# A change to a kernel

A Trainium2 kernel in Tile for eight cores. Each change is traced through the code before it is run; then its result is given, and at the end why.

## The inputs

From the reference program:

~~~python
kernel_name = 'mk_xattn_ffn_d1_seqx_r4_e2babb'
~~~

The reference program's inputs, by name, type and shape, before any split over the cores:

~~~text
x: bfloat16 [8, 512, 256]
ctx_1024: bfloat16 [8, 1601, 256]
L0_xattn_Wq: bfloat16 [256, 256]
L0_xattn_Wk: bfloat16 [256, 256]
L0_xattn_Wv: bfloat16 [256, 256]
L0_xattn_Wo: bfloat16 [256, 256]
L0_ffn_gate_w: bfloat16 [16, 256]
L0_ffn_Wg: bfloat16 [16, 512, 256]
L0_ffn_Wu: bfloat16 [16, 512, 256]
L0_ffn_Wd: bfloat16 [16, 256, 512]
L0_ffn_Ws_g: bfloat16 [512, 256]
L0_ffn_Ws_u: bfloat16 [512, 256]
L0_ffn_Ws_d: bfloat16 [256, 512]
~~~

## The kernel

This version passes the check below.

~~~python
import ml_dtypes
import numpy as np
import concourse.bass as bass
import concourse.tile as tile
from concourse import mybir
from concourse.libnrt import CoreAddress, get_dma_mask_from_physical, logical_to_physical_core_id
BF = mybir.dt.bfloat16
F16 = mybir.dt.float16
F32 = mybir.dt.float32
ALU = mybir.AluOpType
ACTF = mybir.ActivationFunctionType
AX = mybir.AxisListType
L, D, S, H, E, FF = 512, 256, 1601, 16, 16, 512
NS = 13
CAP = 64
CHS = [(0, 256), (256, 128), (384, 128)]
def input_shard_spec():
    ax = ("core_a", "core_b", "hbm")
    return {"x": (ax, None, None), "ctx_1024": (ax, None, None)}
def _consts(nc):
    p = np.arange(128)
    bf = np.zeros((128, 128 + 64 + 128 + 128), np.float32)
    bf[:, 0:128] = np.eye(128)
    bf[:, 128:192] = np.arange(1, 65)[None]
    bf[:, 192:320] = (p[:, None] <= p[None, :])
    bf[:, 320:448] = 1.0
    f = np.zeros((128, 128 + 8 + 32), np.float32)
    f[:, 0:128] = np.eye(128)
    f[:, 128] = np.where((p // 16) % 2 == 1, -1.0, 0.0)
    f[:, 136:168] = np.stack([p < 64, p >= 64], -1)[:, None, None, :].repeat(8, 1).repeat(2, 2).reshape(128, 32)
    return (nc.inline_tensor(bf.astype(ml_dtypes.bfloat16), name="cbf"),
            nc.inline_tensor(f, name="cf32"))
def kernel(tc, ins, outs):
    nc = tc.nc
    x, ctx = ins["x"], ins["ctx_1024"]
    out = outs[0]
    cbf_d, cf_d = _consts(nc)
    from contextlib import ExitStack
    es = ExitStack()
    with es:
        per = es.enter_context(tc.tile_pool(name="per", bufs=1))
        wk = es.enter_context(tc.tile_pool(name="wk", bufs=2))
        att_es = ExitStack()
        att = att_es.enter_context(tc.tile_pool(name="att", bufs=1))
        xr = per.tile([128, 4, D], BF, name="xr")
        xv = x[0].rearrange("(t p) d -> p t d", p=128)
        nc.scalar.dma_start(out=xr[:, 0:2, :], in_=xv[:, 0:2, :])
        nc.scalar.dma_start(out=xr[:, 2:4, :], in_=xv[:, 2:4, :])
        cbf = per.tile([128, 448], BF, name="cbf")
        cf = per.tile([128, 168], F32, name="cf")
        mh = per.tile([128, 1], F32, name="mh")
        wn = {}
        nc.gpsimd.dma_start(out=cbf[:], in_=cbf_d[:, :])
        for nm in ("Wk", "Wq", "Wv"):
            wn[nm] = att.tile([128, 2, D], BF, name=f"{nm}n")
            nc.gpsimd.dma_start(out=wn[nm][:], in_=ins[f"L0_xattn_{nm}"].rearrange("(m p) d -> p m d", p=128))
            if nm == "Wk":
                nc.gpsimd.dma_start(out=cf[:], in_=cf_d[:, :])
        nc.gpsimd.memset(mh[:], -0.5)
        idb, iota1, tri, onesb = cbf[:, 0:128], cbf[:, 128:192], cbf[:, 192:320], cbf[:, 320:448]
        idf, mq, halfm = cf[:, 0:128], cf[:, 128:129], cf[:, 136:168]
        mhalf = mh[:]
        KC = [(0, 512), (512, 1024), (1024, 1536), (1536, S)]
        ctxT = [att.tile([128, 2, 512 if i < 3 else 80], BF, name=f"ctxT{i}") for i in range(4)]
        WkT = att.tile([128, 2, D], BF, name="WkT")
        WqT = att.tile([128, 2, D], BF, name="WqT")
        WvT = att.tile([128, 2, D], BF, name="WvT")
        gwT = per.tile([128, 2, E], BF, name="gwT")
        WsgT = per.tile([128, 2, FF], BF, name="WsgT")
        WsuT = per.tile([128, 2, FF], BF, name="WsuT")
        WsdT = per.tile([128, 4, D], BF, name="WsdT")
        wo_n = att.tile([128, 2, D], BF, name="wo_n")
        WgT = per.tile([128, 2, E * FF], BF, name="WgT")
        WuT = per.tile([128, 2, E * FF], BF, name="WuT")
        WdT = per.tile([128, 4, E * D], BF, name="WdT")
        tr = nc.sync.dma_start_transpose
        tr(out=ctxT[0][:], in_=ctx[0, 0:512, :])
        tr(out=ctxT[1][:], in_=ctx[0, 512:1024, :])
        tr(out=ctxT[2][:], in_=ctx[0, 1024:1536, :])
        tr(out=ctxT[3][:, :, 0:64], in_=ctx[0, 1536:1600, :])
        with nc.allow_non_contiguous_dma(reason="one context row into columns"):
            nc.gpsimd.dma_start(out=ctxT[3][:, :, 64:65],
                                in_=ctx[0, 1600:1601, :].rearrange("o (k p) -> p k o", p=128))
        nc.gpsimd.dma_start(out=wo_n[:], in_=ins["L0_xattn_Wo"].rearrange("(k p) c -> p k c", p=128))
        tr(out=gwT[:], in_=ins["L0_ffn_gate_w"][:, :])
        tr(out=WsgT[:], in_=ins["L0_ffn_Ws_g"][:, :])
        tr(out=WsuT[:], in_=ins["L0_ffn_Ws_u"][:, :])
        tr(out=WsdT[:], in_=ins["L0_ffn_Ws_d"][:, :])
        Wgf = ins["L0_ffn_Wg"].rearrange("e f d -> (e f) d")
        Wuf = ins["L0_ffn_Wu"].rearrange("e f d -> (e f) d")
        Wdf = ins["L0_ffn_Wd"].rearrange("e d f -> (e d) f")
        for i in range(8):
            a, b = i * 2 * FF, (i + 1) * 2 * FF
            tr(out=WgT[:, :, a:b], in_=Wgf[a:b, :])
            tr(out=WuT[:, :, a:b], in_=Wuf[a:b, :])
            a, b = i * 2 * D, (i + 1) * 2 * D
            tr(out=WdT[:, :, a:b], in_=Wdf[a:b, :])
        vt = [att.tile([128, 2, H, 32], BF, name=f"vt{i}") for i in range(7)]
        x1 = [per.tile([128, D], F32, name=f"x1_{i}") for i in range(4)]
        hnb = per.tile([128, 4, D], BF, name="hnb")
        hTh = [per.tile([128, 2, 128], BF, name=f"hTh{i}") for i in range(4)]
        gw32 = per.tile([128, 2, E], F32, name="gw32")
        gws = per.tile([128, E], F32, name="gws")
        psm = per.tile([128, 4, E], F32, name="psm")
        pTa = att.tile([E, 384], F32, name="pTa")
        pTb = att.tile([E, 128], F32, name="pTb")
        topa = att.tile([E, 64], F32, name="topa")
        topb = att.tile([E, 64], F32, name="topb")
        wrk = [att.tile([E, 384], F32, name=f"wrk{i}") for i in range(2)]
        thr = per.tile([E, 1], F32, name="thr")
        WoTd = per.tile([128, 4, D], BF, name="WoTd")
        wod = att.tile([128, 2, 4, 128], BF, name="wod")
        ones_c = att.tile([128, 1], BF, name="ones_c")
        nc.gpsimd.memset(ones_c[:], 1.0)
        vsum = {}
        def layernorm_stats(src, nt):
            st = wk.tile([128, nt, 6], F32, name="st", tag="st")
            mv = wk.tile([128, nt, 2], F32, name="mv", tag="mv")
            for t in range(nt):
                nc.vector.bn_stats(out=st[:, t, :], in_=src[:, t, :])
                nc.vector.bn_aggr(out=mv[:, t, :], in_=st[:, t, :])
            ve = wk.tile([128, nt], F32, name="ve", tag="ve")
            rs = wk.tile([128, nt], F32, name="rs", tag="rs")
            nc.vector.tensor_scalar(out=ve[:], in0=mv[:, :, 1], scalar1=1e-5, scalar2=None, op0=ALU.add)
            nc.gpsimd.tensor_tensor(out=rs[:], in0=ve[:], in1=mhalf.to_broadcast([128, nt]), op=ALU.pow)
            return mv, rs
        ET = mybir.EngineType
        ps_a = es.enter_context(tc.tile_pool(name="ps_a", bufs=2, space=bass.MemoryType.PSUM))
        ps_b = es.enter_context(tc.tile_pool(name="ps_b", bufs=1, space=bass.MemoryType.PSUM))
        ps_o = es.enter_context(tc.tile_pool(name="ps_o", bufs=1, space=bass.MemoryType.PSUM))
        ps_p = es.enter_context(tc.tile_pool(name="ps_p", bufs=1, space=bass.MemoryType.PSUM))
        rr = [0]
        def scbank(nm="sc"):
            rr[0] += 1
            if rr[0] % 3 == 0:
                return ps_b.tile([128, 2, 512], F32, name=nm, tag="scb")
            return ps_a.tile([128, 2, 512], F32, name=nm, tag="sca")
        with tc.tile_pool(name="pp", bufs=7) as pp, \
             tc.tile_pool(name="kq", bufs=1) as kq, \
             tc.tile_pool(name="oe", bufs=1) as oe, \
             tc.manual_schedule(engines={ET.PE, ET.Activation, ET.DVE, ET.Pool}):
            WkD = [att.tile([128, 2, 4, 2, 16], BF, name=f"WkD{g}") for g in range(4)]
            WqD = [att.tile([128, 2, 4, 2, 16], BF, name=f"WqD{g}") for g in range(4)]
            def dup(dst, srcT, g, eng):
                for k in range(2):
                    v = srcT[:, k, 64 * g:64 * g + 64].rearrange("d (h c) -> d h c", c=16)
                    eng.tensor_copy(out=dst[g][:, k], in_=v.unsqueeze(2).to_broadcast([128, 4, 2, 16]))
            def pbank(big, nm):
                if big:
                    return scbank(nm)[:, 0, :]
                t = ps_p.tile([128, 512], F32, name=nm, tag="pp")
                return t[:, :]
            kts = {}
            qts = {}
            def kproj(g, ci, big=False, act=False):
                n = KC[ci][1] - KC[ci][0]
                ps = pbank(big, "kps")[:, 0:n]
                for k in range(2):
                    nc.tensor.matmul(ps, lhsT=WkD[g][:, k], rhs=ctxT[ci][:, k, 0:n], start=(k == 0), stop=(k == 1))
                kt = kq.tile([128, n], F16, name=f"kt{ci}", tag=f"kt{g}_{ci}")
                if act:
                    nc.scalar.copy(out=kt[:], in_=ps)
                else:
                    nc.vector.tensor_copy(out=kt[:], in_=ps)
                kts[g, ci] = kt
            xnT = [att.tile([128, 2, 2, ln], BF, name=f"xnT{c}") for c, (_, ln) in enumerate(CHS)]
            lnst = {}
            def ln1_s(c):
                a, ln = CHS[c]
                lnst[c] = layernorm_stats(xr[:, a // 128:(a + ln) // 128, :], ln // 128)
            def ln1_t(c, t, act=False):
                a, ln = CHS[c]
                mv, rs = lnst[c]
                xn = wk.tile([128, D], F32, name="xn", tag="xn")
                nc.vector.tensor_scalar(out=xn[:], in0=xr[:, a // 128 + t, :], scalar1=mv[:, t, 0:1],
                                        scalar2=rs[:, t:t + 1], op0=ALU.subtract, op1=ALU.mult)
                tp = pbank(act, "xtp")
                for k in range(2):
                    nc.tensor.transpose(tp[:, 128 * k:128 * k + 128], xn[:, 128 * k:128 * k + 128], idf)
                tv = tp[:, 0:256].rearrange("d (k t) -> d k t", k=2)
                sl = slice(t * 128, (t + 1) * 128)
                if act:
                    nc.scalar.copy(out=xnT[c][:, 0, :, sl], in_=tv)
                else:
                    nc.vector.tensor_copy(out=xnT[c][:, 0, :, sl], in_=tv)
                nc.vector.tensor_sub(out=xnT[c][:, 1, :, sl], in0=tv, in1=xnT[c][:, 0, :, sl])
            def qproj(g, c, big=False):
                n = CHS[c][1]
                ps = pbank(big, "qps")[:, 0:n]
                m = 0
                for k in range(2):
                    for hl in range(2):
                        nc.tensor.matmul(ps, lhsT=WqD[g][:, k], rhs=xnT[c][:, hl, k, :], start=(m == 0), stop=(m == 3))
                        m += 1
                hi = wk.tile([128, 512], F16, name="qhi", tag="qhi")
                nc.vector.tensor_copy(out=hi[:, 0:n], in_=ps)
                qt = kq.tile([128, n], F16, name="qt", tag=f"qt{g}_{c}")
                nc.vector.scalar_tensor_tensor(out=qt[:], in0=hi[:, 0:n], scalar=mq, in1=ps, op0=ALU.mult, op1=ALU.add)
                qts[g, c] = qt
            def vproj(i, big=False, act=False):
                ps = pbank(big, "vps")
                n = 128 if i < 6 else 65
                ng = 2 if i < 6 else 1
                for a in range(ng):
                    s = 2 * i + a
                    for k in range(2):
                        nc.tensor.matmul(ps[0:n, 256 * a:256 * a + 256],
                                         lhsT=ctxT[s // 4][:, k, (s % 4) * 128:(s % 4) * 128 + n], rhs=WvT[:, k, :],
                                         start=(k == 0), stop=(k == 1))
                psv = ps[0:n, 0:256 * ng].rearrange("s (a h c) -> s a h c", a=ng, h=H)
                if act:
                    nc.scalar.copy(out=vt[i][0:n, 0:ng, :, 0:16], in_=psv)
                else:
                    nc.vector.tensor_copy(out=vt[i][0:n, 0:ng, :, 0:16], in_=psv)
                nc.vector.tensor_sub(out=vt[i][0:n, 0:ng, :, 16:32], in0=psv, in1=vt[i][0:n, 0:ng, :, 0:16])
            def vs_item(*gs):
                ps = pbank(False, "vsps")
                for i, g in enumerate(gs):
                    for s in range(NS):
                        m = 128 if s < 12 else 65
                        nc.tensor.matmul(ps[:, i:i + 1], lhsT=vt[s // 2][0:m, s % 2, 4 * g:4 * g + 4, :], rhs=ones_c[0:m, :],
                                         start=(s == 0), stop=(s == 12))
                vsum_t = att.tile([128, len(gs)], F32, name=f"vsum{gs[0]}")
                nc.vector.tensor_copy(out=vsum_t[:], in_=ps[:, 0:len(gs)])
                for i, g in enumerate(gs):
                    vsum[g] = vsum_t[:, i:i + 1]
            def prep_wo():
                for k in range(2):
                    src = wo_n[:, k, :].rearrange("o (g h c) -> o g h c", g=4, h=4)
                    dst = wod[:, k, :, :].rearrange("o g (h r c) -> o g h r c", h=4, r=2)
                    for r in range(2):
                        nc.gpsimd.tensor_copy(out=dst[:, :, :, r, :], in_=src)
            def wo_tr():
                t = ps_p.tile([128, 4, 256], BF, name="wotp", tag="pp")
                for g in range(4):
                    for k in range(2):
                        nc.tensor.transpose(t[:, g, 128 * k:128 * k + 128], wod[:, k, g, :], idb)
                nc.vector.tensor_scalar(out=WoTd[:], in0=t[:], scalar1=0.5, scalar2=None, op0=ALU.mult)
            def kq_item(g):
                ps = pbank(False, "kqps")
                for k in range(2):
                    nc.tensor.matmul(ps[:, 256:321], lhsT=WkD[g][:, k], rhs=ctxT[3][:, k, 0:65], start=(k == 0), stop=(k == 1))
                m = 0
                for k in range(2):
                    for hl in range(2):
                        nc.tensor.matmul(ps[:, 0:256], lhsT=WqD[g][:, k], rhs=xnT[0][:, hl, k, :], start=(m == 0), stop=(m == 3))
                        m += 1
                hi = wk.tile([128, 512], F16, name="qhi", tag="qhi")
                nc.vector.tensor_copy(out=hi[:, 0:256], in_=ps[:, 0:256])
                qt = kq.tile([128, 256], F16, name="qt", tag=f"qt{g}_0")
                nc.vector.scalar_tensor_tensor(out=qt[:], in0=hi[:, 0:256], scalar=mq, in1=ps[:, 0:256], op0=ALU.mult, op1=ALU.add)
                kt = kq.tile([128, 65], F16, name="kt3", tag=f"kt{g}_3")
                nc.vector.tensor_copy(out=kt[:], in_=ps[:, 256:321])
                qts[g, 0] = qt
                kts[g, 3] = kt
            def qall(c):
                ps = pbank(False, "qaps")
                for g in range(4):
                    m = 0
                    for k in range(2):
                        for hl in range(2):
                            nc.tensor.matmul(ps[:, 128 * g:128 * g + 128], lhsT=WqD[g][:, k], rhs=xnT[c][:, hl, k, :],
                                             start=(m == 0), stop=(m == 3))
                            m += 1
                hi = wk.tile([128, 512], F16, name="qhi", tag="qhi")
                nc.vector.tensor_copy(out=hi[:], in_=ps)
                qt = kq.tile([128, 512], F16, name="qta", tag=f"qta{c}")
                nc.vector.scalar_tensor_tensor(out=qt[:], in0=hi[:], scalar=mq, in1=ps, op0=ALU.mult, op1=ALU.add)
                for g in range(4):
                    qts[g, c] = qt[:, 128 * g:128 * g + 128]
            ohl = {}
            pend = []
            def units(c):
                ln = CHS[c][1]
                per_u = 512 // ln
                sl = list(range(NS - 1))
                gr = [sl[i:i + per_u] for i in range(0, NS - 1, per_u)]
                return [(g, c, ln, sp) for g in range(4) for sp in gr]
            ots = {}
            def issue_av():
                (g, c, ln, sp), pts = pend.pop(0)
                if (g, c) not in ots:
                    ots[g, c] = ps_o.tile([128, 512], F32, name="ot", tag="o")
                ot = ots[g, c]
                for s, hp in pts:
                    m = 128 if s < 12 else 65
                    for j in range(4):
                        nc.tensor.matmul(ot[32 * j:32 * j + 32, 0:ln], lhsT=vt[s // 2][0:m, s % 2, 4 * g + j, :],
                                         rhs=hp[j], start=(s == 0), stop=(s == 12), skip_group_check=True)
                if sp[-1] == 11:
                    oh = oe.tile([128, ln], BF, name=f"oh{g}", tag=f"oh{g}{ln}")
                    ol = oe.tile([128, ln], BF, name=f"ol{g}", tag=f"ol{g}{ln}")
                    nc.vector.tensor_scalar(out=oh[:], in0=ot[:, 0:ln], scalar1=vsum[g], scalar2=None, op0=ALU.add)
                    nc.vector.scalar_tensor_tensor(out=ol[:], in0=ot[:, 0:ln], scalar=vsum[g], in1=oh[:],
                                                   op0=ALU.add, op1=ALU.subtract)
                    ohl[g, c] = (oh, ol)
            def run_unit(u, items, lag):
                g, c, ln, sp = u
                qt = qts[g, c]
                sets = [sp] + ([[12]] if sp[-1] == 11 else [])
                byh = {}
                for p2 in range(2):
                    for ss in sets:
                        m = 128 if ss[0] < 12 else 65
                        ns = len(ss)
                        sc = scbank()
                        for ai, s in enumerate(ss):
                            for hh in range(2):
                                j = 2 * p2 + hh
                                nc.tensor.matmul(sc[0:m, hh, ai * ln:(ai + 1) * ln],
                                                 lhsT=kts[g, s // 4][32 * j:32 * j + 32, (s % 4) * 128:(s % 4) * 128 + m],
                                                 rhs=qt[32 * j:32 * j + 32, :], start=True, stop=True,
                                                 tile_position=(32 * j, 0))
                        if m == 128:
                            pt = pp.tile([128, 2, 512], F16, name="pt", tag="pt")
                        else:
                            pt = oe.tile([128, 2, ln], F16, name="ptt", tag=f"ptt{p2}{ln}")
                        nc.scalar.activation(out=pt[0:m, :, 0:ns * ln], in_=sc[0:m, :, 0:ns * ln], func=ACTF.Tanh, scale=0.125)
                        for ai, s in enumerate(ss):
                            for hh in range(2):
                                byh[s, 2 * p2 + hh] = pt[0:m, hh, ai * ln:(ai + 1) * ln]
                pts = [(s, [byh[s, j] for j in range(4)]) for ss in sets for s in ss]
                pend.append((u, pts))
                while len(pend) > lag:
                    issue_av()
                for fn in items:
                    fn()
            def gw_item():
                ps = pbank(False, "gwps")
                for k in range(2):
                    nc.tensor.matmul(ps[:, 0:E], lhsT=onesb, rhs=gwT[:, k, :], start=(k == 0), stop=(k == 1))
                nc.vector.tensor_copy(out=gws[:], in_=ps[:, 0:E])
                nc.vector.tensor_copy(out=gw32[:], in_=gwT[:])
            def post_a(c, t):
                a = CHS[c][0]
                ps = pbank(False, "x1ps")
                n = 0
                for i in range(2):
                    for g in range(4):
                        nc.tensor.matmul(ps[:, 0:D], lhsT=ohl[g, c][i][:, t * 128:(t + 1) * 128],
                                         rhs=WoTd[:, g, :], start=(n == 0), stop=(n == 7))
                        n += 1
                tt = a // 128 + t
                nc.vector.tensor_add(out=x1[tt][:], in0=ps[:, 0:D], in1=xr[:, tt, :])
            hns = {}
            def post_n(tt):
                st = wk.tile([128, 6], F32, name="st2", tag="st2")
                mv = wk.tile([128, 2], F32, name="mv2", tag="mv2")
                nc.vector.bn_stats(out=st[:], in_=x1[tt][:])
                nc.vector.bn_aggr(out=mv[:], in_=st[:])
                ve = wk.tile([128, 1], F32, name="ve2", tag="ve2")
                rs = wk.tile([128, 1], F32, name="rs2", tag="rs2")
                tm = wk.tile([128, E], F32, name="tm2", tag="tm2")
                nc.vector.tensor_scalar(out=ve[:], in0=mv[:, 1:2], scalar1=1e-5, scalar2=None, op0=ALU.add)
                nc.gpsimd.tensor_tensor(out=rs[:], in0=ve[:], in1=mhalf, op=ALU.pow)
                nc.vector.tensor_scalar(out=tm[:], in0=gws[:], scalar1=mv[:, 0:1], scalar2=None, op0=ALU.mult)
                hns[tt] = (mv, rs, tm)
            xts = {}
            def post_t(tt):
                tp = pbank(False, "xtp2")
                for k in range(2):
                    nc.tensor.transpose(tp[:, 128 * k:128 * k + 128], x1[tt][:, 128 * k:128 * k + 128], idf)
                xt = wk.tile([128, 2, 128], F32, name="xt32", tag="xn")
                nc.vector.tensor_copy(out=xt[:], in_=tp[:, 0:256].rearrange("d (k t) -> d k t", k=2))
                xts[tt] = xt
            def post_hn(tt):
                mv, rs, tm = hns[tt]
                nc.gpsimd.tensor_scalar(out=hnb[:, tt, :], in0=x1[tt][:], scalar1=mv[:, 0:1],
                                        scalar2=rs[:], op0=ALU.subtract, op1=ALU.mult)
            def post_h(tt, act=False):
                tp = ps_p.tile([128, 2, 512], BF, name="htp", tag="pp")
                for k in range(2):
                    nc.tensor.transpose(tp[:, 0, 128 * k:128 * k + 128], hnb[:, tt, 128 * k:128 * k + 128], idb)
                tv = tp[:, 0, 0:256].rearrange("d (k t) -> d k t", k=2)
                if act:
                    nc.scalar.copy(out=hTh[tt][:], in_=tv)
                else:
                    nc.vector.tensor_copy(out=hTh[tt][:], in_=tv)
            zs = {}
            def post_c1(tts):
                nt = len(tts)
                lgp = pbank(False, "lg")
                for i, tt in enumerate(tts):
                    for k in range(2):
                        nc.tensor.matmul(lgp[:, i * E:(i + 1) * E], lhsT=xts[tt][:, k, :], rhs=gw32[:, k, :],
                                         start=(k == 0), stop=(k == 1))
                z = wk.tile([128, nt, E], F32, name="z", tag=f"z{nt}")
                mx = wk.tile([128, nt], F32, name="mx", tag=f"mx{nt}")
                for i, tt in enumerate(tts):
                    nc.vector.tensor_sub(out=z[:, i], in0=lgp[:, i * E:(i + 1) * E], in1=hns[tt][2][:])
                nc.vector.reduce_max(out=mx[:], in_=z[:], axis=AX.X)
                for i, tt in enumerate(tts):
                    nc.vector.tensor_scalar(out=z[:, i], in0=z[:, i], scalar1=mx[:, i:i + 1], scalar2=hns[tt][1][:],
                                            op0=ALU.subtract, op1=ALU.mult)
                zs[tts[0]] = z
            def post_c2(tts):
                nt = len(tts)
                z = zs[tts[0]]
                sa = wk.tile([128, 2, nt, E], F32, name="sa", tag=f"sa{nt}")
                nc.scalar.activation(out=sa[:, 1], in_=z[:], func=ACTF.Sigmoid, scale=-1.0)
                nc.scalar.activation(out=sa[:, 0], in_=z[:], func=ACTF.Sigmoid)
                ri = wk.tile([128, nt, E], F32, name="ri", tag=f"ri{nt}")
                nc.vector.reciprocal(out=ri[:], in_=sa[:, 1])
                ee = wk.tile([128, nt, E], F32, name="ee", tag=f"ee{nt}")
                nc.vector.tensor_mul(out=ee[:], in0=sa[:, 0], in1=ri[:])
                s8 = wk.tile([128, nt, 16], F32, name="s8", tag=f"s8{nt}")
                nc.vector.tensor_add(out=s8[:, :, 0:8], in0=ee[:, :, 0:8], in1=ee[:, :, 8:16])
                for (o, n, d) in ((0, 4, 8), (8, 2, 12), (12, 1, 14)):
                    v = s8[:, :, o:o + 2 * n].rearrange("p t (n two) -> p t n two", two=2)
                    nc.vector.tensor_add(out=s8[:, :, d:d + n], in0=v[:, :, :, 0], in1=v[:, :, :, 1])
                nc.vector.reciprocal(out=s8[:, :, 15], in_=s8[:, :, 14])
                nc.vector.tensor_mul(out=psm[:, tts[0]:tts[0] + nt, :], in0=ee[:],
                                     in1=s8[:, :, 15:16].to_broadcast([128, nt, E]))
            def post_d(tts, dst, off):
                nt = len(tts)
                pt = pbank(False, "ptp")
                for i, tt in enumerate(tts):
                    nc.tensor.transpose(pt[0:E, 128 * i:128 * i + 128], psm[:, tt, :], idf)
                nc.vector.tensor_copy(out=dst[:, off:off + 128 * nt], in_=pt[0:E, 0:128 * nt])
            cur = {}
            def sort_round(r, src, n, top):
                c_ = src[:, 0:n] if r == 0 else cur["v"]
                nc.vector.max(out=top[:, 8 * r:8 * r + 8], in_=c_)
                if r < 7:
                    nx = wrk[r % 2][:, 0:n]
                    nc.vector.match_replace(out=nx, in_to_replace=top[:, 8 * r:8 * r + 8], in_values=c_, imm_value=-1.0)
                    cur["v"] = nx
            def wtrans(nm, dst, dd):
                tp = ps_a.tile([128, 2, 1024], BF, name="wtp", tag="sca") if rr[0] % 3 != 2 else ps_b.tile([128, 2, 1024], BF, name="wtp", tag="scb")
                rr[0] += 1
                tv = tp[:, 0, 0:512].rearrange("d (k c) -> d k c", k=2)
                for k in range(2):
                    for m in range(2):
                        nc.tensor.transpose(tv[:, k, 128 * m:128 * m + 128], wn[nm][:, m, 128 * k:128 * k + 128], idb)
                if dd is not None:
                    for k in range(2):
                        nc.vector.tensor_copy(out=dd[0][:, k], in_=tv[:, k, 0:64].rearrange("d (h c) -> d h c", c=16)
                                              .unsqueeze(2).to_broadcast([128, 4, 2, 16]))
                nc.scalar.copy(out=dst[:], in_=tv)
            warm = wod[:, 0].rearrange("p a b -> p (a b)")
            nc.vector.memset(warm, 0.0)
            wps_ = pbank(True, "wrm")
            for _ in range(6):
                nc.tensor.matmul(wps_, lhsT=warm[:, 0:128], rhs=warm, start=True, stop=True)
            ln1_s(0)
            wtrans("Wk", WkT, WkD)
            ln1_t(0, 0, True)
            ln1_t(0, 1, True)
            wtrans("Wq", WqT, WqD)
            kproj(0, 0, True, True)
            qproj(0, 0, True)
            wtrans("Wv", WvT, None)
            kproj(0, 1, True, True)
            vproj(0, True, True)
            kproj(0, 2, True, True)
            kproj(0, 3, True, True)
            vproj(1, True, True)
            vproj(2, True, True)
            for g in range(1, 4):
                dup(WkD, WkT, g, nc.gpsimd)
                dup(WqD, WqT, g, nc.gpsimd)
            prep_wo()
            P = lambda f, *a: (lambda: f(*a))
            V, K, Q, LS, LT, VS, WO = (lambda i: P(vproj, i)), (lambda g, ci: P(kproj, g, ci)), (lambda g, c: P(qproj, g, c)), \
                (lambda c: P(ln1_s, c)), (lambda c, t: P(ln1_t, c, t)), (lambda *g: P(vs_item, *g)), (lambda: P(wo_tr))
            KQ, QA = (lambda g: P(kq_item, g)), (lambda c: P(qall, c))
            SR = lambda r: P(sort_round, r, pTa, 384, topa)
            plan = {
                0: [V(3)], 1: [KQ(1)], 2: [V(4)], 3: [K(1, 0)], 4: [V(5)], 5: [V(6)], 6: [VS(0), K(1, 1)], 7: [K(1, 2)],
                8: [VS(1, 2, 3)], 9: [KQ(2)], 10: [K(2, 0)], 11: [K(2, 1)], 12: [WO()], 13: [K(2, 2)], 14: [LS(1)],
                15: [KQ(3)], 16: [K(3, 0)], 17: [K(3, 1)], 18: [LT(1, 0)], 19: [K(3, 2)], 21: [QA(1)],
                22: [P(gw_item)], 25: [P(post_a, 0, 0), P(post_n, 0)], 26: [P(post_a, 0, 1), P(post_n, 1)],
                27: [P(post_t, 0), P(post_hn, 0)], 28: [P(post_t, 1), P(post_hn, 1)],
                29: [P(post_c1, (0, 1))], 30: [P(post_c2, (0, 1)), LS(2)], 31: [P(post_h, 0)], 32: [LT(2, 0)], 33: [QA(2)],
                34: [P(post_h, 1)], 35: [P(post_d, (0, 1), pTa, 0)], 37: [P(post_a, 1, 0), P(post_n, 2)], 38: [P(post_t, 2), P(post_hn, 2)],
                39: [P(post_c1, (2,))], 40: [P(post_c2, (2,))], 41: [P(post_h, 2)], 42: [P(post_d, (2,), pTa, 256)],
                44: [SR(0), SR(1)], 45: [SR(2), SR(3)], 46: [SR(4), SR(5)], 47: [SR(6), SR(7)],
            }
            allu = [u for c in range(3) for u in units(c)]
            for i, u in enumerate(allu):
                run_unit(u, plan.get(i, []), 2 if i < len(allu) - 2 else 1)
            issue_av()
            acc = ps_b.tile([128, 2, 512], F32, name="acc", tag="scb")
            def sgu(t):
                w = ps_a.tile([128, 2, 512], F32, name="sgu", tag="sca")
                for i, wt in enumerate((WsgT, WsuT)):
                    for k in range(2):
                        nc.tensor.matmul(w[:, i, :], lhsT=hTh[t][:, k, :], rhs=wt[:, k, :], start=(k == 0), stop=(k == 1))
                return w
            spare = {2: (xr[:].rearrange("p a b -> p (a b)").rearrange("p (a b) -> p a b", a=2), WsgT),
                     3: (WoTd[:].rearrange("p a b -> p (a b)").rearrange("p (a b) -> p a b", a=2), WsuT)}
            def smid(t, w):
                if t < 2:
                    gu = pp.tile([128, 2, 512], BF, name="sgu2", tag="pt")
                    hh = pp.tile([128, 512], BF, name="shh", tag="pt")
                    guv, hv = gu[:], hh[:]
                else:
                    guv, hv = spare[t][0], spare[t][1][:, 0, :]
                nc.scalar.activation(out=guv[:, 0, :], in_=w[:, 0, :], func=ACTF.Gelu)
                nc.scalar.copy(out=guv[:, 1, :], in_=w[:, 1, :])
                nc.gpsimd.tensor_tensor(out=hv, in0=guv[:, 1, :], in1=guv[:, 0, :], op=ALU.mult)
                return hv
            def str_(t, hh):
                hp = ps_o.tile([128, 4, 128], BF, name="shp", tag="o")
                for f in range(4):
                    nc.tensor.transpose(hp[:, f, :], hh[:, 128 * f:128 * f + 128], idb)
                if t < 2:
                    hT = pp.tile([128, 4, 128], BF, name="shT", tag="pt")
                    hv = hT[:]
                else:
                    hv = spare[t][1][:, 1, :].rearrange("p (a b) -> p a b", a=4)
                nc.scalar.copy(out=hv, in_=hp[:])
                return hv
            def sdn(t, hT):
                for f in range(4):
                    nc.tensor.matmul(acc[:, t // 2, (t % 2) * 256:(t % 2) * 256 + 256], lhsT=hT[:, f, :], rhs=WsdT[:, f, :],
                                     start=(f == 0 and t % 2 == 0), stop=False, skip_group_check=True)
            post_a(2, 0)
            post_n(3)
            post_t(3)
            w0 = sgu(0)
            post_c1((3,))
            post_hn(3)
            post_c2((3,))
            w1 = sgu(1)
            post_d((3,), pTb, 0)
            for r in range(8):
                sort_round(r, pTb, 128, topb)
            mg = att.tile([E, 64], F32, name="mg")
            nc.vector.tensor_max(out=mg[:], in0=topa[:], in1=topb[:, ::-1])
            nc.vector.tensor_reduce(out=thr[:], in_=mg[:], axis=AX.X, op=ALU.min)
            h0 = smid(0, w0)
            h1 = smid(1, w1)
            post_h(3, True)
            t0_ = str_(0, h0)
            w2 = sgu(2)
            t1_ = str_(1, h1)
            w3 = sgu(3)
            sdn(0, t0_)
            sdn(1, t1_)
            h2 = smid(2, w2)
            h3 = smid(3, w3)
            psp = per.tile([128, 4, 2, E], BF, name="psp")
            nc.gpsimd.tensor_copy(out=psp[:, :, 0, :], in_=psm[:])
            nc.gpsimd.tensor_sub(out=psp[:, :, 1, :], in0=psm[:], in1=psp[:, :, 0, :])
            thp = ps_p.tile([128, 512], F32, name="thp", tag="pp")
            nc.tensor.transpose(thp[:, 0:E], thr[:].to_broadcast([E, 128]), idf[0:E, 0:E])
            m2 = per.tile([128, 4, 2, E], BF, name="m2")
            thb = thp[:, 0:E].unsqueeze(1).to_broadcast([128, 4, E])
            nc.vector.tensor_tensor(out=m2[:, :, 0, :], in0=psm[:], in1=thb, op=ALU.is_gt)
            nc.vector.tensor_tensor(out=m2[:, :, 1, :], in0=psm[:], in1=thb, op=ALU.is_equal)
            cps = ps_p.tile([128, 512], F32, name="cps", tag="pp")
            for t in range(4):
                nc.tensor.matmul(cps[:, 128:144], lhsT=onesb, rhs=m2[:, t, 0, :], start=(t == 0), stop=(t == 3))
            for t in range(4):
                o = cps[:, 32 * t:32 * t + 32]
                for t2 in range(t + 1):
                    nc.tensor.matmul(o, lhsT=(tri if t2 == t else onesb), rhs=m2[:, t2], start=(t2 == 0), stop=(t2 == t))
            ng = per.tile([128, E], F32, name="ng")
            nc.vector.tensor_copy(out=ng[:], in_=cps[:, 128:144])
            cpv = cps[:, 0:128].rearrange("p (t a e) -> p t a e", t=4, a=2)
            s1 = per.tile([128, 4, E], F32, name="s1")
            s2 = per.tile([128, 4, E], F32, name="s2")
            slot = per.tile([128, 4, E], BF, name="slot")
            nc.vector.tensor_add(out=s2[:], in0=cpv[:, :, 1, :], in1=ng[:].unsqueeze(1).to_broadcast([128, 4, E]))
            nc.vector.tensor_mul(out=s1[:], in0=cpv[:, :, 0, :], in1=m2[:, :, 0, :])
            nc.vector.tensor_mul(out=s2[:], in0=s2[:], in1=m2[:, :, 1, :])
            nc.vector.tensor_add(out=slot[:], in0=s1[:], in1=s2[:])
            t2_ = str_(2, h2)
            sdn(2, t2_)
            t3_ = str_(3, h3)
            sdn(3, t3_)
        att_es.close()
        ex = es.enter_context(tc.tile_pool(name="ex", bufs=1))
        ex2 = es.enter_context(tc.tile_pool(name="ex2", bufs=2))
        xtT = ex.tile([128, 2, E * CAP], BF, name="xtT")
        cmbT = [ex.tile([128, L], BF, name=f"cmbT{i}") for i in range(8)]
        wcol = ex.tile([128, 8], F32, name="wcol")
        mine = [ex.tile([128, D], BF, name=f"mine{t}") for t in range(4)]
        every = [ex.tile([128, 8, D], BF, name=f"every{t}") for t in range(4)]
        for t in range(4):
            nc.gpsimd.memset(every[t][:], 0.0)
        oneh = [[ex.tile([128, 8, CAP], BF, name=f"oneh{t}{hf}") for hf in range(2)] for t in range(4)]
        with tc.manual_schedule(engines={ET.PE, ET.Activation, ET.DVE, ET.Pool}):
            def dispatch(hf):
                w = ps_a.tile([128, 2, 512], F32, name="xtp", tag="sca")
                for k in range(2):
                    for t in range(4):
                        nc.tensor.matmul(w[:, k, :], lhsT=hnb[:, t, 128 * k:128 * k + 128], rhs=oneh[t][hf][:],
                                         start=(t == 0), stop=(t == 3))
                    nc.scalar.copy(out=xtT[:, k, 512 * hf:512 * hf + 512], in_=w[:, k, :])
            for hf in range(2):
                for t in range(4):
                    nc.vector.tensor_tensor(out=oneh[t][hf][:], in0=iota1.unsqueeze(1).to_broadcast([128, 8, CAP]),
                                            in1=slot[:, t, 8 * hf:8 * hf + 8].unsqueeze(2).to_broadcast([128, 8, CAP]),
                                            op=ALU.is_equal)
            gus, hTs, ews = {}, {}, {}
            def GU(pr):
                w = ps_a.tile([128, 2, 512], F32, name="gu", tag="sca")
                for i, wt in enumerate((WgT, WuT)):
                    for k in range(2):
                        for b in range(2):
                            e = 2 * pr + b
                            nc.tensor.matmul(w[64 * b:64 * b + 64, i, :], lhsT=xtT[:, k, e * CAP:(e + 1) * CAP],
                                             rhs=wt[:, k, e * FF:(e + 1) * FF], start=(k == 0), stop=(k == 1), skip_group_check=True)
                ge = ex2.tile([128, 512], BF, name="ge", tag="ge")
                nc.scalar.activation(out=ge[:], in_=w[:, 0, :], func=ACTF.Gelu)
                hh = ex2.tile([128, 512], BF, name="hh", tag="hh")
                nc.vector.tensor_mul(out=hh[:], in0=w[:, 1, :], in1=ge[:])
                gus[pr] = hh
            def T(pr):
                hp = ps_o.tile([128, 4, 128], BF, name="hp", tag="o")
                for f in range(4):
                    nc.tensor.transpose(hp[:, f, :], gus[pr][:, 128 * f:128 * f + 128], idb)
                hT = ex2.tile([128, 4, 128], BF, name="hT", tag="hT")
                nc.vector.tensor_copy(out=hT[:], in_=hp[:])
                hTs[pr] = hT
            def CT(pr):
                cp = ps_o.tile([128, 4, 128], BF, name="cp", tag="o")
                for t in range(4):
                    nc.tensor.transpose(cp[:, t, :], oneh[t][pr // 4][:, 2 * (pr % 4):2 * (pr % 4) + 2, :], idb)
                nc.scalar.copy(out=cmbT[pr][:], in_=cp[:].rearrange("p a b -> p (a b)"))
            def DN(pr):
                eo = ps_p.tile([128, 512], F32, name="eo", tag="pp")
                for f in range(4):
                    for b in range(2):
                        e = 2 * pr + b
                        nc.tensor.matmul(eo[64 * b:64 * b + 64, 0:D], lhsT=hTs[pr][:, f, 64 * b:64 * b + 64],
                                         rhs=WdT[:, f, e * D:(e + 1) * D], start=(f == 0), stop=(f == 3), skip_group_check=True)
                ew = ex2.tile([128, D], BF, name="ew", tag="ew")
                nc.scalar.activation(out=ew[:], in_=eo[:, 0:D], func=ACTF.Copy, scale=wcol[:, pr:pr + 1])
                ews[pr] = ew
            def CB(pr):
                for t in range(4):
                    nc.tensor.matmul(acc[:, t // 2, (t % 2) * 256:(t % 2) * 256 + 256], lhsT=cmbT[pr][:, t * 128:(t + 1) * 128],
                                     rhs=ews[pr][:], start=False, stop=(pr == 7), skip_group_check=True)
            def WC():
                wps = ps_p.tile([128, 512], F32, name="wps", tag="pp")
                for pr in range(8):
                    for t in range(4):
                        o = 2 * (pr % 4)
                        nc.tensor.matmul(wps[:, 4 * pr:4 * pr + 4], lhsT=oneh[t][pr // 4][:, o:o + 2, :],
                                         rhs=psp[:, t, :, 2 * pr:2 * pr + 2], start=(t == 0), stop=(t == 3))
                wm = ex.tile([128, 8, 4], F32, name="wm")
                nc.vector.tensor_mul(out=wm[:], in0=wps[:, 0:32].rearrange("p (a b) -> p a b", b=4),
                                     in1=halfm.rearrange("p (a b) -> p a b", b=4))
                nc.vector.reduce_sum(out=wcol[:], in_=wm[:], axis=AX.X)
            dispatch(0)
            CT(0)
            GU(0)
            dispatch(1)
            WC()
            GU(1)
            for pr in range(8):
                T(pr)
                if pr < 6:
                    GU(pr + 2)
                if pr < 7:
                    CT(pr + 1)
                else:
                    CB(6)
                DN(pr)
                if 0 < pr < 7:
                    CB(pr - 1)
            CB(7)
            for t in range(4):
                nc.vector.tensor_add(out=mine[t][:], in0=acc[:, t // 2, (t % 2) * 256:(t % 2) * 256 + 256], in1=x1[t][:])
        ov = out.rearrange("b (t p) d -> p b t d", p=128)
        with tc.collective(replica_groups=[list(range(8))], shared_outs=[every[t][:] for t in range(4)], sems=4) as cc:
            for arm in tc.SwitchCoreId([ET.Pool], n=128):
                r = arm.logical % 8
                node = arm.node_id_4
                phys = [logical_to_physical_core_id(arm.logical - r + i, node) for i in range(8)]
                masks = [get_dma_mask_from_physical(phys[i], phys[0]) for i in range(8)]
                root = CoreAddress.from_physical(phys[0])
                if r == 0:
                    cc.wait_entry_barrier(synchronizes=[])
                for t in range(4):
                    if r == 0:
                        cc.wait_inc(cc.sems[t], sum(bin(masks[i]).count("1") for i in range(1, 8)), acquire=[every[t][:]])
                    else:
                        cc.remote_dma(every[t][:, r, :], mine[t][:], remote_sem=cc.sems[t],
                                      pid=root.pnc, routing_id=root.rid, dma_engine_mask=masks[r])
        for t in range(4):
            nc.scalar.dma_start(out=ov[:, 0, t, :], in_=mine[t][:])
        for t in range(4):
            nc.sync.dma_start(out=ov[:, 1:8, t, :], in_=every[t][:, 1:8, :])
~~~

## The check

Each version is built for the chip and then run in the instruction-level simulator with its race detector on. The run must end, and the outputs must be finite and agree with the reference within bounds. A version can fail by a data race, a semaphore race, a deadlock, NaN or inf, wrong values, a read of memory that it has not written, or a refusal by the build. The simulator fills memory that was never written with NaN and refuses most reads of bytes that still belong to an earlier tile. Tile gives a tile its slot at its first write; tiles of one tag take their slots in the order in which the code first writes them, while other ready work may be reordered; a deadlock over slots is found when the kernel is built.

## Change 1, to the kernel above

~~~diff
--- before.py
+++ after.py
@@ -13,6 +13,7 @@
 L, D, S, H, E, FF = 512, 256, 1601, 16, 16, 512
 NS = 13
 CAP = 64
+FILL = 1
 CHS = [(0, 256), (256, 128), (384, 128)]
 def input_shard_spec():
     ax = ("core_a", "core_b", "hbm")
@@ -277,16 +278,26 @@
                 gr = [sl[i:i + per_u] for i in range(0, NS - 1, per_u)]
                 return [(g, c, ln, sp) for g in range(4) for sp in gr]
             ots = {}
-            def issue_av():
-                (g, c, ln, sp), pts = pend.pop(0)
+            def filler(ot, ln, n):
+                for _ in range(n):
+                    nc.tensor.matmul(ot[:, ln:2 * ln], lhsT=idb, rhs=cbf[:, 0:ln], start=False, stop=False,
+                                     skip_group_check=True)
+            def issue_av(part=None, fill=0):
+                (g, c, ln, sp), pts = pend[0]
                 if (g, c) not in ots:
                     ots[g, c] = ps_o.tile([128, 512], F32, name="ot", tag="o")
                 ot = ots[g, c]
-                for s, hp in pts:
+                hf = len(sp) // 2
+                for s, hp in (pts if part is None else pts[:hf] if part == 0 else pts[hf:]):
                     m = 128 if s < 12 else 65
                     for j in range(4):
                         nc.tensor.matmul(ot[32 * j:32 * j + 32, 0:ln], lhsT=vt[s // 2][0:m, s % 2, 4 * g + j, :],
                                          rhs=hp[j], start=(s == 0), stop=(s == 12), skip_group_check=True)
+                if fill:
+                    filler(ot, ln, fill)
+                if part == 0:
+                    return
+                pend.pop(0)
                 if sp[-1] == 11:
                     oh = oe.tile([128, ln], BF, name=f"oh{g}", tag=f"oh{g}{ln}")
                     ol = oe.tile([128, ln], BF, name=f"ol{g}", tag=f"ol{g}{ln}")
@@ -294,36 +305,56 @@
                     nc.vector.scalar_tensor_tensor(out=ol[:], in0=ot[:, 0:ln], scalar=vsum[g], in1=oh[:],
                                                    op0=ALU.add, op1=ALU.subtract)
                     ohl[g, c] = (oh, ol)
-            def run_unit(u, items, lag):
+            tails = {}
+            def qk(sc, g, c, j, s, bank, off, m):
+                ln = CHS[c][1]
+                nc.tensor.matmul(sc[0:m, bank, off:off + ln],
+                                 lhsT=kts[g, s // 4][32 * j:32 * j + 32, (s % 4) * 128:(s % 4) * 128 + m],
+                                 rhs=qts[g, c][32 * j:32 * j + 32, :], start=True, stop=True,
+                                 tile_position=(32 * j, 0))
+            def run_unit(u, ia, ib, lag, fill):
                 g, c, ln, sp = u
-                qt = qts[g, c]
-                sets = [sp] + ([[12]] if sp[-1] == 11 else [])
+                tail = sp[-1] == 11 and (g, c) not in tails
                 byh = {}
+                busy = len(pend) >= lag
                 for p2 in range(2):
-                    for ss in sets:
-                        m = 128 if ss[0] < 12 else 65
-                        ns = len(ss)
-                        sc = scbank()
-                        for ai, s in enumerate(ss):
+                    sc = scbank()
+                    for ai, s in enumerate(sp):
+                        for hh in range(2):
+                            qk(sc, g, c, 2 * p2 + hh, s, hh, ai * ln, 128)
+                    pt = pp.tile([128, 2, 512], F16, name="pt", tag="pt")
+                    nc.scalar.activation(out=pt[:], in_=sc[:], func=ACTF.Tanh, scale=0.125)
+                    for ai, s in enumerate(sp):
+                        for hh in range(2):
+                            byh[s, 2 * p2 + hh] = pt[:, hh, ai * ln:(ai + 1) * ln]
+                    if p2 == 0:
+                        if busy:
+                            issue_av(0, fill)
+                        for fn in ia:
+                            fn()
+                if tail:
+                    gs = (g,) if c == 0 else (g, g + 1)
+                    sc = scbank()
+                    pt = oe.tile([128, 2, 512], F16, name="ptt", tag="ptt")
+                    w = len(gs) * ln
+                for p2 in range(2):
+                    if tail:
+                        for i, gg in enumerate(gs):
                             for hh in range(2):
-                                j = 2 * p2 + hh
-                                nc.tensor.matmul(sc[0:m, hh, ai * ln:(ai + 1) * ln],
-                                                 lhsT=kts[g, s // 4][32 * j:32 * j + 32, (s % 4) * 128:(s % 4) * 128 + m],
-                                                 rhs=qt[32 * j:32 * j + 32, :], start=True, stop=True,
-                                                 tile_position=(32 * j, 0))
-                        if m == 128:
-                            pt = pp.tile([128, 2, 512], F16, name="pt", tag="pt")
-                        else:
-                            pt = oe.tile([128, 2, ln], F16, name="ptt", tag=f"ptt{p2}{ln}")
-                        nc.scalar.activation(out=pt[0:m, :, 0:ns * ln], in_=sc[0:m, :, 0:ns * ln], func=ACTF.Tanh, scale=0.125)
-                        for ai, s in enumerate(ss):
-                            for hh in range(2):
-                                byh[s, 2 * p2 + hh] = pt[0:m, hh, ai * ln:(ai + 1) * ln]
-                pts = [(s, [byh[s, j] for j in range(4)]) for ss in sets for s in ss]
+                                qk(sc, gg, c, 2 * p2 + hh, 12, hh, p2 * w + i * ln, 65)
+                    if p2 == 0 and busy:
+                        issue_av(1, fill)
+                if tail:
+                    nc.scalar.activation(out=pt[0:65], in_=sc[0:65], func=ACTF.Tanh, scale=0.125)
+                    for i, gg in enumerate(gs):
+                        tails[gg, c] = [pt[0:65, j % 2, (j // 2) * w + i * ln:(j // 2) * w + (i + 1) * ln] for j in range(4)]
+                pts = [(s, [byh[s, j] for j in range(4)]) for s in sp]
+                if sp[-1] == 11:
+                    pts.append((12, tails[g, c]))
                 pend.append((u, pts))
                 while len(pend) > lag:
                     issue_av()
-                for fn in items:
+                for fn in ib:
                     fn()
             def gw_item():
                 ps = pbank(False, "gwps")
@@ -466,19 +497,21 @@
             KQ, QA = (lambda g: P(kq_item, g)), (lambda c: P(qall, c))
             SR = lambda r: P(sort_round, r, pTa, 384, topa)
             plan = {
-                0: [V(3)], 1: [KQ(1)], 2: [V(4)], 3: [K(1, 0)], 4: [V(5)], 5: [V(6)], 6: [VS(0), K(1, 1)], 7: [K(1, 2)],
+                0: [V(3)], 1: [KQ(1)], 2: [V(4)], 3: [K(1, 0)], 4: [V(5)], 5: [V(6)], 6: ([VS(0)], [K(1, 1)]), 7: [K(1, 2)],
                 8: [VS(1, 2, 3)], 9: [KQ(2)], 10: [K(2, 0)], 11: [K(2, 1)], 12: [WO()], 13: [K(2, 2)], 14: [LS(1)],
                 15: [KQ(3)], 16: [K(3, 0)], 17: [K(3, 1)], 18: [LT(1, 0)], 19: [K(3, 2)], 21: [QA(1)],
                 22: [P(gw_item)], 25: [P(post_a, 0, 0), P(post_n, 0)], 26: [P(post_a, 0, 1), P(post_n, 1)],
                 27: [P(post_t, 0), P(post_hn, 0)], 28: [P(post_t, 1), P(post_hn, 1)],
-                29: [P(post_c1, (0, 1))], 30: [P(post_c2, (0, 1)), LS(2)], 31: [P(post_h, 0)], 32: [LT(2, 0)], 33: [QA(2)],
+                29: [P(post_c1, (0, 1))], 30: ([P(post_c2, (0, 1))], [LS(2)]), 31: [P(post_h, 0)], 32: [LT(2, 0)], 33: [QA(2)],
                 34: [P(post_h, 1)], 35: [P(post_d, (0, 1), pTa, 0)], 37: [P(post_a, 1, 0), P(post_n, 2)], 38: [P(post_t, 2), P(post_hn, 2)],
                 39: [P(post_c1, (2,))], 40: [P(post_c2, (2,))], 41: [P(post_h, 2)], 42: [P(post_d, (2,), pTa, 256)],
                 44: [SR(0), SR(1)], 45: [SR(2), SR(3)], 46: [SR(4), SR(5)], 47: [SR(6), SR(7)],
             }
             allu = [u for c in range(3) for u in units(c)]
             for i, u in enumerate(allu):
-                run_unit(u, plan.get(i, []), 2 if i < len(allu) - 2 else 1)
+                it = plan.get(i, ([], []))
+                ia, ib = it if isinstance(it, tuple) else ([], it)
+                run_unit(u, ia, ib, 2 if i < len(allu) - 2 else 1, FILL if not (ia or ib) else 0)
             issue_av()
             acc = ps_b.tile([128, 2, 512], F32, name="acc", tag="scb")
             def sgu(t):
~~~

### Trace

1. The hunks in order.
   - `FILL = 1` is a new module constant.
   - `filler` is new. It writes `ot[:, ln:2 * ln]` in the "o" bank of `ps_o` from `idb` and `cbf[:, 0:ln]`.
   - `issue_av` gains `part` and `fill`. It looks at `pend[0]`, splits `pts` at `hf`, and pops only after part 1 or a whole call.
   - `run_unit` is rebuilt. The two main `sc` tiles remain, and s=12 moves to a single `sc` and a single `ptt` of [128, 2, 512] F16. For c>0 that tile serves two heads groups, g and g+1. AV halves go between the QK groups, and items are split into `ia` and `ib`.
   - Plan entries 6 and 30 become tuples, and the driver loop unpacks them.

2. Queue arithmetic of `pend`. There are 24 units for c=0 (6 per g), 12 for c=1 and 12 for c=2, so 48. Run 0 and run 1 find 0 and 1 pending, so `busy` is false and no AV runs. Run 2 finds 2, is busy, issues unit 0 in two halves, pops, and appends to reach 2 again. Run 25 issues unit 23. Run 46 has lag 1: it finds units 44 and 45, issues 44 in halves, appends 46, and the `while` issues 45 whole. Run 47 issues 46, and the final `issue_av()` issues 47. Every unit is issued once, in order.

3. Does a half lose or repeat an s? For c=0, `len(sp)` is 2 and `hf` is 1; for c>0 it is 4 and 2. `pts[:hf]` and `pts[hf:]` partition the list, and the appended `(12, tails[g, c])` is last, so in a split call it falls in part 1. s=0 with `start` always comes first in the first unit, and s=12 with `stop` precedes the two DVE reads of `ot`.

4. Do operands exist earlier than AV now needs them? Previously AV of unit 5 ran in run 7 before run 7's items; it still does. It needs `vt[5]`, `vt[6]` (V(5) at 4, V(6) at 5) and `vsum[0]` (VS(0), now `ia` of 6). Unit 3 runs in run 5 and reads `vt[3]` from V(3) at 0. Unit 11 runs in run 13, after VS(1, 2, 3) at 8. For QK, unit 8 needs `kts[1, 1]`, made by `ib` of 6, and unit 10 needs `kts[1, 2]`, made at 7. `post_a(0, 0)` in 25 is a plain list, hence `ib`, and runs after AV of unit 23 has written `ohl[3, 0]`. `post_a(1, 0)` in 37 follows AV of unit 35. All are produced first.

5. Tail contents. For c=0, `gs=(g,)` and w=256. Offsets are `p2 * 256`, so each of the two banks gets columns 0:256 and 256:512. For c=1, `gs=(0, 1)` at unit 26, w=256, offsets `p2*256 + i*128`, again covering 0:512 in both banks. `activation(out=pt[0:65], in_=sc[0:65])` thus reads only written PSUM. The slice for j uses bank `j % 2` and half `j // 2`, matching `2 * p2 + hh`. At unit 29 `(1, 1)` is in `tails`, so nothing is recomputed. At unit 26 `qts[1, 1]` comes from QA(1) at 21 and `kts[1, 3]` from KQ(1) at 1. Unit 47 finds `tails[3, 2]` from unit 44. The lookups are complete.

6. One `ptt` slot: is it overwritten before its last read? It is written at 5, 11, 17, 23, 26, 32, 38 and 44. Unit 23's tail is read in run 25, before 26. Unit 26's tile is read last by unit 29's AV in run 31, before 32. Unit 32's is read last by unit 35's in run 37, before 38. Unit 38's is read by 41's in run 43, before 44. The PE reads always precede, in program order, the tail matmuls that the next ACT write follows, so no slot cycle exists either. The old four tags cost 3072 bytes and the new one 2048, so space falls.

7. `sc` slots. Between the tail's `scbank()` and its activation only `issue_av(1, fill)` runs, and that takes the "o" bank. Items use `ps_p`. No bank is requested while the tail's is half written. `pt` still peaks at 6 of 7: four for two pending units plus two.

8. Row tiles in one bank. Formerly each `sc` bank saw one j. Now tail bank 0 takes j=0, then j=2, and bank 1 takes j=1, then j=3, from row tiles 0, 32, 64 and 96. The Trainium skill's PSUM page says writes from different row tiles into one bank and quadrant at the same time raise a collision, and semaphores do not separate two PE instructions here. What stands between them? The loop calls `issue_av(1, fill)` after p2=0 and before p2=1. At unit 5 that is `pts[1:]` of unit 3: four matmuls with K=128 over column groups 0 to 3. At unit 26 it is s=2, 3 of unit 24 (units 24 to 26 are g=0 of c=1), eight matmuls. Every tail unit has index 5 or more, so `busy` is always true and part 1 is never empty.

9. Is that enough? An AV matmul uses all four row groups, including the strip j=0 streams through. QK j=2 needs the strip that AV occupies. The TensorE page says matmuls start and complete in program order, and concurrency exists only between tiles that share no sub-arrays. So j=2 is kept from overlapping j=0 by full-row work that conflicts with both. Within p2=0 at c>0 the order is j=0, 1, 0, 1 and each bank sees one row tile. No pair overlaps, provided the detector credits the intervening work.

10. Filler bits. Fill is nonzero only for units without items: 20, 23, 24, 36 and 43 (0 and 1 have items). In run 20 AV of unit 18 opens g=3: s=0 with `start=True` for each j clears all four quadrants over the whole bank. The filler then finds clear bits in 256:512 and overwrites; its next call adds. Run 36 handles unit 34, whose tile was opened in run 35, so columns 128:256 are clear. Nothing ever reads those columns: `oh` and `ol` read `ot[:, 0:ln]`. Filler has `start=False`, so it clears no bits of the AV sums.

11. Filler ordering and legality. In run 43 unit 41 ends: s=12, filler, then the DVE reads, in that program order, so Tile makes DVE wait on PE for that bank. Operands are bf16 in SBUF, K=128, M=128, N at most 256, inside one bank. `cbf[:, 0:256]` holds identity, iota and the first half of tri, all finite and loaded at the start. The largest entry is 64, so a few sums stay small.

12. Driver. A list entry gives `([], it)`, a tuple unpacks to two lists, and the default is a tuple, so no entry is misread.

13. Weighing. No certain fault was found. The riskiest new access is the tail's second half, j=2 and 3 writing banks that j=0 and 1 wrote; it is closed by `issue_av(1, fill)` between the two, always present and full-row. A collision report there is the leading way to be wrong, with the filler's unread accumulation second. The forecast is that the version passes.

Verdict before the run: it passes the check (chance of passing: 76 in 100).

### Result

The version failed with a data race.

~~~text
concourse.bass_interp.WorkerRaceCondition: Worker process crashed during simulation: 1 (exit code 1), 2 (exit code 1), 3 (exit code 1), 4 (exit code 1), 5 (exit code 1), 6 (exit code 1), 7 (exit code 1), 8 (exit code 1)
Worker 1 raised bass_rust.PsumBankConflict: PSUM bank conflict (core 0): PE WRITE(sc_503) and the earlier PE WRITE(sc_503) both use PSUM bank 4, partitions 0-31, and nothing orders them: the earlier instruction is PE instruction #282 and engine PE is only synchronized with PE instructions through #240. PSUM collision: two Tensor Engine matmuls from different row tiles (stationary operands at SBUF partitions 0 and 64, tiling mode 32x128) write the same PSUM bank quadrant (partitions 0-64 and 0-64) without ordering. The PE array runs different row tiles of one tiling mode concurrently; on trn2 t [cut]
Prior Instruction I-505 :  PE Matmult wait:S[Activation_88]>=22 out=[dt.float32@sc_503_set:[[1024, 65], [1, 256]]] in=[dt.float16@qt_291_set:[[256, 32], [1, 256]], dt.float16@kt3_319_set:[[65, 32], [1, 65]]] start_tensor_calc=True stop_tensor_calc=True tile_size=(32, 128) tile_position=(0, 0) ldweights=False  layer=timed_kernel
Current Instruction I-511 :  PE Matmult out=[dt.float32@sc_503_set+256:[[1024, 65], [1, 256]]] in=[dt.float16@qt_291_set+16384:[[256, 32], [1, 256]], dt.float16@kt3_319_set+4160:[[65, 32], [1, 65]]] start_tensor_calc=True stop_tensor_calc=True tile_size=(32, 128) tile_position=(64, 0) ldweights=False  layer=timed_kernel
Prior Instruction Traceback:
File "kernel.py", line 514, in kernel
run_unit(u, ia, ib, 2 if i < len(allu) - 2 else 1, FILL if not (ia or ib) else 0)
File "kernel.py", line 344, in run_unit
qk(sc, gg, c, 2 * p2 + hh, 12, hh, p2 * w + i * ln, 65)
File "kernel.py", line 311, in qk
nc.tensor.matmul(sc[0:m, bank, off:off + ln],
~~~

## Trying a fix

The message names two PE writes of `sc_503` in PSUM bank 4: prior I-505, tile position (0, 0), and current I-511, position (64, 0), at offset +256. They are QK of j=0 and j=2 of the c=0 tail, where `p2 * w` is 256. Change 1 takes one `sc = scbank()` before the `p2` loop, so bank 0 holds j=0 and j=2, bank 1 holds j=1 and j=3. Step 8 saw this; step 9 wrongly took `issue_av(1, fill)` for an ordering. Queue order does not separate row tiles of one tiling mode in one bank and quadrant. The paired c>0 tails repeat the slip. Each `p2` needs its own `sc`, read by its own Tanh; then a bank sees one row tile, and slot reuse waits for the Tanh. The shared `ptt` can stay.

~~~diff
--- before.py
+++ after.py
@@ -335,16 +335,17 @@
                 if tail:
                     gs = (g,) if c == 0 else (g, g + 1)
-                    sc = scbank()
                     pt = oe.tile([128, 2, 512], F16, name="ptt", tag="ptt")
                     w = len(gs) * ln
                 for p2 in range(2):
                     if tail:
+                        sc = scbank()
                         for i, gg in enumerate(gs):
                             for hh in range(2):
-                                qk(sc, gg, c, 2 * p2 + hh, 12, hh, p2 * w + i * ln, 65)
+                                qk(sc, gg, c, 2 * p2 + hh, 12, hh, i * ln, 65)
+                        nc.scalar.activation(out=pt[0:65, :, p2 * w:(p2 + 1) * w], in_=sc[0:65, :, 0:w],
+                                             func=ACTF.Tanh, scale=0.125)
                     if p2 == 0 and busy:
                         issue_av(1, fill)
                 if tail:
-                    nc.scalar.activation(out=pt[0:65], in_=sc[0:65], func=ACTF.Tanh, scale=0.125)
                     for i, gg in enumerate(gs):
                         tails[gg, c] = [pt[0:65, j % 2, (j // 2) * w + i * ln:(j // 2) * w + (i + 1) * ln] for j in range(4)]
~~~

Bank hh of each tail `sc` now receives only j = 2 * p2 + hh, also when two groups share it. The QK writes cover columns 0:w with w = 256, exactly what Tanh reads, and the two Tanh calls fill `ptt` at the offsets `tails` uses. The extra bank request adds no slot cycle, since every earlier Tanh reads QK already issued. The filler's accumulation in unread columns was hidden by the first fault and remains the main risk; a pass is likely. Chance of passing: 85 in 100.

The patched version passed the check.

The run confirms that one `sc` per `p2` clears the report, and the unread filler columns raised none; the patched version was not run on a chip. The patch cures the fault. It gives up the tail's single score tile and single Tanh, so each tail takes two of each. The one `ptt` tag, the paired groups for c>0, the split AV and the filler stay.

## Why change 1 failed

The deciding rule is that of the message and of the Trainium skill's PSUM page: two TensorE writes from different row tiles of one tiling mode may not meet in one bank and quadrant, and software has to order them. The unit is the bank and quadrant, so disjoint columns do not help.

Before the change, `sc = scbank()` stood inside the `p2` loop, so each bank of a score tile received one j.

Whether full-row matmuls queued between the two writes would keep them apart on a chip was not run.

The trace in hindsight. Step 8 found the pair of row tiles and quoted the rule, and step 9 then closed it wrongly: "So j=2 is kept from overlapping j=0 by full-row work that conflicts with both." The TensorE page gives program-order start and completion, and it also describes row tiles running concurrently. Its condition that row groups differ is given for LDWEIGHTS beside in-flight matmuls, not as the rule on sub-arrays that step 9 reports. The fence was the trace's own inference, and the clause "provided the detector credits the intervening work" left it untested.

The printed code showed the danger: the change dropped the score tile per `p2`, and added no wait between the two passes. Step 13 ranked this access as riskiest but still called it closed.

Recounted, these hold: the fill units of step 10 are 20, 23, 24, 36 and 43, the `ptt` sizes of step 6 are 3072 bytes against 2048, and by step 8 four AV matmuls of unit 3 do stand in the gap. The patched version keeps the filler and the single `ptt` slot, and its run reported no second fault.

To carry over. When a change merges score tiles whose matmuls use different `tile_position` rows, list the row tiles that write each PSUM bank and quadrant. Two of them of one tiling mode in one bank and quadrant need a real ordering, or one has to move to another bank or quadrant or onto the other's row tile; disjoint columns or unrelated matmuls queued between them are not shown to suffice.
